# A change to a kernel

A Trainium2 kernel in raw Bass. Each change is traced through the code before it is run; then its result is given, and at the end why.

## The inputs

From the reference program:

~~~python
kernel_name = 'mk_flamingo_gated_d1_seqx_r4_b8c6f4'
~~~

The reference program's inputs, by name, type and shape:

~~~text
x: float32 [128, 128, 256]
ctx_1024: float32 [128, 128, 256]
g_xattn: float32 [1]
g_ffn: float32 [1]
L0_xattn_Wq: float32 [256, 256]
L0_xattn_bq: float32 [256]
L0_xattn_Wk: float32 [256, 256]
L0_xattn_bk: float32 [256]
L0_xattn_Wv: float32 [256, 256]
L0_xattn_bv: float32 [256]
L0_xattn_Wo: float32 [256, 256]
L0_xattn_bo: float32 [256]
L0_ffn_w_gate: float32 [1024, 256]
L0_ffn_w_up: float32 [1024, 256]
L0_ffn_w_down: float32 [256, 1024]
~~~

## The kernel

This version passes the check below.

~~~python
import concourse.bass as bass
from concourse import mybir
from contextlib import ExitStack
F32 = mybir.dt.float32
F32R = mybir.dt.float32r
F16 = mybir.dt.float16
BF16 = mybir.dt.bfloat16
ALU = mybir.AluOpType
ACT = mybir.ActivationFunctionType
AX = mybir.AxisListType
P = 128
BANK = 512
HI, LO = 0, 1
TERMS = ((HI, HI), (LO, HI), (HI, LO))
Q_STACK, K_STACK = (HI, LO, HI), (HI, HI, LO)
LN_EPS = 1e-5
QUANT_MIN = 1e-5
QMAX = 127.0
ROUND16 = 1536.0
ROUND32 = 12582912.0
MASKED = -1e30
def flamingo_block(nc, x, ctx_in, g_x, g_f, wq, bq, wk, bk, wv, bv, wo, bo, w_gate, w_up, w_down, out):
    N_SEQ, T, D = x.shape
    INNER = w_gate.shape[0]
    HEADS, HD = 16, D // 16
    DC = D // P
    IC = INNER // P
    HPC = P // HD
    VW = 32
    HALF = INNER // 2
    PAIR_HD = 2 * HD
    STACK = len(TERMS) * PAIR_HD
    HB = HEADS // (2 * DC)
    PAIRS = N_SEQ // 2
    assert T == P and DC == 2 and HALF == BANK and PAIRS > 6
    SCALE = float(HD) ** -0.5
    es = ExitStack()
    with es:
        def sb(name, shape, dt=F32):
            return es.enter_context(nc.sbuf_tensor(name, shape, dt))
        def sem(name):
            return es.enter_context(nc.semaphore(name))
        psum = es.enter_context(nc.psum_tensor("psum", [P, 8 * BANK], F32))
        def bank(b, n=1):
            return psum[:, b * BANK:(b + n) * BANK]
        ident = sb("ident", [P, P])
        ident16 = sb("ident16", [P, P], F16)
        ones = sb("ones", [P, P])
        ident_b = sb("ident_b", [P, P], BF16)
        causal = sb("causal", [P, P], BF16)
        minus_half = sb("minus_half", [P, 2])
        w_t = [sb(f"w_t{n}", [P, 2, DC, D], F32R) for n in range(4)]
        wg_t = sb("wg_t", [P, DC, INNER], F16)
        wu_t = sb("wu_t", [P, DC, INNER], F16)
        wd_t = sb("wd_t", [P, IC, D], F16)
        bq_c = sb("bq_c", [P, DC])
        bk_c = sb("bk_c", [P, DC])
        bv_c = sb("bv_c", [P, DC])
        bo_b = sb("bo_b", [P, D])
        bo_eff = sb("bo_eff", [P, D])
        gates = sb("gates", [P, 2])
        tgates = sb("tgates", [P, 2])
        wabs = sb("wabs", [P, 3])
        wmean = sb("wmean", [P, 3])
        wscale = sb("wscale", [P, 3])
        cst = sb("cst", [P, 4])
        x_in = sb("x_in", [P, 2, D])
        c_in = sb("c_in", [P, 2, D])
        xb = sb("xb", [P, 3, 2, D])
        xn = sb("xn", [P, 2, D])
        xn_t = sb("xn_t", [P, 2, DC, 2 * P], F32R)
        c_t = sb("c_t", [P, 2, DC, 2 * P], F32R)
        q_t = sb("q_t", [P, 2, DC, 2, P], F32R)
        k_t = sb("k_t", [P, 2, DC, 2, P], F32R)
        q_stk = [sb(f"q_stk{n}", [STACK, HB, DC, 2, P], F32R) for n in range(2)]
        k_stk = [sb(f"k_stk{n}", [STACK, 2, HB, DC, 2, P], F32R) for n in range(2)]
        v_sb = sb("v_sb", [P, 2, 2, HEADS, VW])
        o_t = sb("o_t", [P, 2, DC, P], F32R)
        row_max = sb("row_max", [P, HEADS])
        row_rcp = sb("row_rcp", [P, HEADS])
        x1 = sb("x1", [P, 2, D])
        xq_t = sb("xq_t", [P, DC, P], F16)
        st1 = sb("st1", [P, 2, 6])
        mv1 = sb("mv1", [P, 2, 2])
        ln1 = sb("ln1", [P, 2, 3])
        st2 = sb("st2", [P, 6])
        mv2 = sb("mv2", [P, 2])
        ln2 = sb("ln2", [P, 4])
        sm = sb("sm", [P, 2, 16])
        (X_MAX, X_SCALE, X_RCP, X_FACTOR, G_FACTOR, H_OWN, H_MAX, H_SCALE, H_RCP, H_FACTOR, Y_FACTOR) = range(11)
        def row(scales, parity, column):
            return scales[:, parity, column:column + 1]
        X_V = x.rearrange("(n s) t d -> n t s d", s=2)
        C_V = ctx_in.rearrange("(n s) t d -> n t s d", s=2)
        x_ld, c_ld = sem("x_ld"), sem("c_ld")
        w_in = [sem(f"w_in{n}") for n in range(4)]
        g_in = [sem(f"g_in{n}") for n in range(3)]
        b_in, gates_in = sem("b_in"), sem("gates_in")
        made = sem("made")
        zeroed, vz = sem("zeroed"), sem("vz")
        w_tr = sem("w_tr")
        w_hi = sem("w_hi")
        w_lo = sem("w_lo")
        tg_done = sem("tg_done")
        bvb_done = sem("bvb_done")
        wof_done = sem("wof_done")
        bo_mm = sem("bo_mm")
        dset = sem("dset")
        abs_done = sem("abs_done")
        abs_mm = sem("abs_mm")
        g_rnd, tern = sem("g_rnd"), sem("tern")
        g_tr = sem("g_tr")
        g_ev = sem("g_ev")
        setup = ExitStack()
        def tmp(name, shape, dt=F32):
            return setup.enter_context(nc.sbuf_tensor(name, shape, dt))
        zeros = tmp("zeros", [P, P])
        w_nat = tmp("w_nat", [P, 4, DC, D])
        wo_f = tmp("wo_f", [P, DC, D])
        g_nat = tmp("g_nat", [P, 3, 2 * INNER])
        g_tern = tmp("g_tern", [P, 3, 2 * INNER], F16)
        bv_b = tmp("bv_b", [P, DC, P])
        with nc.Block() as block:
            @block.sync
            def _(sp):
                for n, w in enumerate((wq, wk)):
                    rows = w.rearrange("(h c e) i -> c e h i", h=HB, c=DC)
                    for c in range(DC):
                        sp.dma_start(w_nat[:, n, c, :], rows[c]).then_inc(w_in[n], 16)
                for n, w in ((2, wv), (3, wo)):
                    sp.dma_start(w_nat[:, n], w.rearrange("(c p) i -> p c i", p=P)).then_inc(w_in[n], 32)
                for n, w in enumerate((w_gate, w_up)):
                    sp.dma_start(g_nat[:, n, :].rearrange("p (c i) -> p c i", i=D),
                                 w.rearrange("(c p) i -> p c i", p=P)).then_inc(g_in[n], 16)
                sp.dma_start(g_nat[:, 2, :].rearrange("p (c i) -> p c i", i=INNER),
                             w_down.rearrange("(c p) i -> p c i", p=P)).then_inc(g_in[2], 16)
                sp.dma_start(c_in[:, :, :], C_V[0]).then_inc(c_ld, 32)
                sp.dma_start(x_in[:, :, :], X_V[0]).then_inc(x_ld, 32)
            @block.scalar
            def _(act):
                for n, g in enumerate((g_x, g_f)):
                    act.dma_start(gates[:, n:n + 1], g.rearrange("(a d) -> a d", a=1).to_broadcast((P, 1))).then_inc(gates_in, 16)
                with nc.allow_non_contiguous_dma(reason="a few hundred bias values"):
                    for dst, src in ((bq_c, bq), (bk_c, bk)):
                        rows = src.rearrange("(h c e one) -> c e h one", h=HB, c=DC, one=1)
                        for c in range(DC):
                            act.dma_start(dst[:, c:c + 1], rows[c]).then_inc(b_in, 16)
                    act.dma_start(bv_c[:, :], bv.rearrange("(c p) -> p c", p=P)).then_inc(b_in, 16)
                act.dma_start(bo_b[:, :], bo.rearrange("(a d) -> a d", a=1).to_broadcast((P, D))).then_inc(b_in, 16)
                act.wait_ge(gates_in, 2 * 16)
                nc.scalar.activation(tgates[:, :], gates[:, :], ACT.Tanh).then_inc(tg_done, 1)
                act.wait_ge(tg_done, 1)
                for n in range(4):
                    act.wait_ge(w_tr, n + 1)
                    nc.scalar.activation(w_t[n][:, HI].rearrange("p c o -> p (c o)"), bank(n), ACT.Identity,
                                         scale=(SCALE, 1.0, 1.0, tgates[:, 0:1])[n]).then_inc(w_hi, 1)
                for n in range(3):
                    act.wait_ge(g_rnd, n + 1)
                    nc.scalar.activation(g_tern[:, n, :], g_nat[:, n, :], ACT.Copy, bias=-ROUND32).then_inc(tern, 1)
            @block.gpsimd
            def _(pool):
                nc.gpsimd.memset(ones[:, :], 1.0).then_inc(made, 1)
                pool.wait_ge(made, 1)
                nc.gpsimd.affine_select(out=ident[:, :], in_=ones[:, :], compare_op=ALU.is_equal, fill=0.0, base=0,
                                        pattern=[[1, P]], channel_multiplier=-1).then_inc(made, 1)
                pool.wait_ge(made, 2)
                nc.gpsimd.tensor_copy(ident16[:, :], ident[:, :]).then_inc(made, 1)
                nc.gpsimd.memset(minus_half[:, :], -0.5)
                nc.gpsimd.tensor_copy(ident_b[:, :], ident[:, :])
                nc.gpsimd.memset(zeros[:, :], 0.0).then_inc(zeroed, 1)
                pool.wait_ge(zeroed, 1)
                nc.gpsimd.affine_select(out=causal[:, :], in_=zeros[:, :], compare_op=ALU.is_ge, fill=MASKED, base=0,
                                        pattern=[[-1, P]], channel_multiplier=1)
                for n in range(2):
                    nc.gpsimd.memset(k_stk[n][:, :, :, :, :, :].bitcast(F32), 0.0)
                nc.gpsimd.memset(v_sb[:, :, :, :, HD:VW], 0.0).then_inc(vz, 1)
                pool.wait_ge(vz, 1)
                nc.gpsimd.memset(v_sb[:, :, :, :, HD:HD + 1], 1.0).then_inc(vz, 1)
                pool.wait_ge(vz, 2)
            @block.tensor
            def _(pe):
                pe.wait_ge(made, 3)
                for n in range(4):
                    pe.wait_ge(w_in[n], 32)
                    for ic in range(DC):
                        for oc in range(DC):
                            at = n * BANK + ic * D + oc * P
                            last = nc.tensor.transpose(psum[:, at:at + P], w_nat[:, n, oc, ic * P:(ic + 1) * P], ident[:, :])
                    last.then_inc(w_tr, 1)
                pe.wait_ge(abs_done, 3)
                nc.tensor.matmul(bank(5)[:, 0:3], ones[:, :], wabs[:, :], start=True, stop=True).then_inc(abs_mm, 1)
                pe.wait_ge(bvb_done, 1)
                pe.wait_ge(wof_done, 1)
                for ic in range(DC):
                    last = nc.tensor.matmul(bank(4)[:, 0:D], bv_b[:, ic, :], wo_f[:, ic, :], start=ic == 0, stop=ic == DC - 1)
                last.then_inc(bo_mm, 1)
                for n in range(3):
                    pe.wait_ge(tern, n + 1)
                    if n == 1:
                        pe.wait_ge(w_lo, 4)
                        pe.wait_ge(wof_done, 1)
                    b0 = (6, 0, 2)[n]
                    dst = bank(b0, 2).bitcast(F16)
                    for k in range(IC):
                        for c in range(DC):
                            if n < 2:
                                src, at = g_tern[:, n, k * D + c * P:k * D + (c + 1) * P], c * INNER + k * P
                            else:
                                src, at = g_tern[:, n, c * INNER + k * P:c * INNER + (k + 1) * P], k * D + c * P
                            last = nc.tensor.transpose(dst[:, at:at + P], src, ident16[:, :])
                    last.then_inc(g_tr, 1)
            @block.vector
            def _(dve):
                steps = [0]
                def link(ins):
                    steps[0] += 1
                    ins.then_inc(dset, 1)
                    dve.wait_ge(dset, steps[0])
                def sum_abs(n):
                    dve.wait_ge(g_in[n], 16)
                    nc.vector.tensor_reduce(out=wabs[:, n:n + 1], in_=g_nat[:, n, :], axis=AX.X, op=ALU.add,
                                            apply_absolute_value=True).then_inc(abs_done, 1)
                def low_part(n):
                    dve.wait_ge(w_hi, n + 1)
                    lo, hi = (w_t[n][:, part].rearrange("p c o -> p (c o)") for part in (LO, HI))
                    nc.vector.scalar_tensor_tensor(out=lo, in0=bank(n), scalar=(SCALE, 1.0, 1.0, tgates[:, 0:1])[n],
                                                   in1=hi.bitcast(F32), op0=ALU.mult, op1=ALU.subtract).then_inc(w_lo, 1)
                sum_abs(0)
                low_part(0)
                low_part(1)
                sum_abs(1)
                low_part(2)
                low_part(3)
                nc.vector.tensor_scalar(wo_f[:, :, :].rearrange("p c o -> p (c o)"), bank(3), tgates[:, 0:1], None,
                                        ALU.mult).then_inc(wof_done, 1)
                dve.wait_ge(b_in, 6 * 16)
                nc.vector.tensor_copy(bv_b[:, :, :], bv_c[:, :].unsqueeze(2).to_broadcast((P, DC, P))).then_inc(bvb_done, 1)
                sum_abs(2)
                dve.wait_ge(abs_mm, 1)
                link(nc.vector.tensor_scalar(wmean[:, :], bank(5)[:, 0:3], 1.0 / (INNER * D), QUANT_MIN, ALU.mult, ALU.max))
                link(nc.vector.reciprocal(wscale[:, :], wmean[:, :]))
                link(nc.vector.tensor_scalar(cst[:, 0:1], wmean[:, 0:1], 0.5 / QMAX, None, ALU.mult))
                link(nc.vector.tensor_scalar(cst[:, 1:2], cst[:, 0:1], wmean[:, 1:2], 1.0 / QMAX, ALU.mult, ALU.mult))
                link(nc.vector.tensor_scalar(cst[:, 2:3], wmean[:, 2:3], tgates[:, 1:2], 1.0 / QMAX, ALU.mult, ALU.mult))
                for n in range(3):
                    v = g_nat[:, n, :]
                    link(nc.vector.tensor_scalar(v, v, wscale[:, n:n + 1], 1.0, ALU.mult, ALU.min))
                    nc.vector.tensor_scalar(v, v, -1.0, ROUND32, ALU.max, ALU.add).then_inc(g_rnd, 1)
                nc.vector.tensor_scalar(bq_c[:, :], bq_c[:, :], SCALE, None, ALU.mult)
                dve.wait_ge(bo_mm, 1)
                nc.vector.scalar_tensor_tensor(out=bo_eff[:, :], in0=bo_b[:, :], scalar=tgates[:, 0:1],
                                               in1=bank(4)[:, 0:D], op0=ALU.mult, op1=ALU.add)
                for n, dst in enumerate((wg_t, wu_t, wd_t)):
                    dve.wait_ge(g_tr, n + 1)
                    nc.vector.tensor_copy(dst[:, :, :].rearrange("p a b -> p (a b)"),
                                          bank((6, 0, 2)[n], 2).bitcast(F16)).then_inc(g_ev, 1)
                dve.wait_ge(g_ev, 3)
        setup.close()
        x_f = sb("x_f", [P, DC * 2 * P])
        c_f = sb("c_f", [P, DC * 2 * P])
        q_f = sb("q_f", [P, DC * 2 * P])
        k_f = sb("k_f", [P, DC * 2 * P])
        s_low = sb("s_low", [P, HEADS, P])
        prob_t = sb("prob_t", [P, HEADS, P])
        o_raw = sb("o_raw", [P, 4 * P])
        o_n = sb("o_n", [P, D])
        xc = sb("xc", [P, D])
        xq = sb("xq", [P, D], F16)
        th = sb("th", [P, 2, HALF])
        gu = sb("gu", [P, 2, HALF])
        h = sb("h", [P, 2, HALF])
        hq = sb("hq", [P, INNER], F16)
        h_t = sb("h_t", [P, INNER], F16)
        y = sb("y", [P, 2, D])
        k_ld, q_ld = sem("k_ld"), sem("q_ld")
        y_st = [sem("y_st0"), sem("y_st1")]
        ctx_cp, k_cp, xn_cp, q_cp = sem("ctx_cp"), sem("k_cp"), sem("xn_cp"), sem("q_cp")
        ctx_tr, ctx_hi, ctx_lo = sem("ctx_tr"), sem("ctx_hi"), sem("ctx_lo")
        ln1_st = sem("ln1_st")
        ln1_ag = sem("ln1_ag")
        ln1_sm = sem("ln1_sm")
        ln1_rs = sem("ln1_rs")
        xn_ok = sem("xn_ok")
        xn_tr, xn_hi, xn_lo = sem("xn_tr"), sem("xn_hi"), sem("xn_lo")
        k_mm, k_hi, k_lo = sem("k_mm"), sem("k_hi"), sem("k_lo")
        q_mm, q_hi, q_lo = sem("q_mm"), sem("q_hi"), sem("q_lo")
        v_mm, v_ok = sem("v_mm"), sem("v_ok")
        xb_ok = sem("xb_ok")
        s_mm = [sem("s_mm0"), sem("s_mm1")]
        s_max = [sem("s_max0"), sem("s_max1")]
        s_sub = [sem("s_sub0"), sem("s_sub1")]
        p_tr = [sem("p_tr0"), sem("p_tr1")]
        p_ok = [sem("p_ok0"), sem("p_ok1")]
        pv_mm = [sem("pv_mm0"), sem("pv_mm1")]
        o_ok = sem("o_ok")
        on_tr, on_rc, on_ok = sem("on_tr"), sem("on_rc"), sem("on_ok")
        ot_tr, ot_hi, ot_lo = sem("ot_tr"), sem("ot_hi"), sem("ot_lo")
        xo_mm, x1_ok = sem("xo_mm"), sem("x1_ok")
        ln2_st, ln2_ag, ln2_sm, ln2_rs, xc_ok = sem("ln2_st"), sem("ln2_ag"), sem("ln2_sm"), sem("ln2_rs"), sem("xc_ok")
        x_max_ok, x_scale_ok, x_rcp_ok, x_factor_ok = sem("x_row_max"), sem("x_row_scale"), sem("x_row_rcp"), sem("x_row_factor")
        xq_ok, xq_tr, xqt_ok = sem("xq_ok"), sem("xq_tr"), sem("xqt_ok")
        gu_mm = [sem("gu_mm0"), sem("gu_mm1")]
        th_ok = [sem("th_ok0"), sem("th_ok1")]
        gu_ok = [sem("gu_ok0"), sem("gu_ok1")]
        h_ok = [sem("h_ok0"), sem("h_ok1")]
        gs_ok = sem("gs_ok")
        h_own_ok, h_max_ok, h_scale_ok, h_rcp_ok, h_factor_ok, y_factor_ok = (
            sem(n) for n in ("h_own", "h_row_max", "h_row_scale", "h_row_rcp", "h_row_factor", "y_factor"))
        hq_ok, h_tr, ht_ok = sem("hq_ok"), sem("h_tr"), sem("ht_ok")
        dn_mm, y_ok = sem("dn_mm"), sem("y_ok")
        S_B = [bank(0, 2), bank(2, 2)]
        GATE, UP = bank(4), bank(5)
        DOWN = bank(7)[:, 0:D]
        XQ16 = bank(4).bitcast(F16)
        T16 = bank(5).bitcast(F16)
        IN_T, B6, B7 = bank(4), bank(6), bank(7)
        OT_PS, XO_PS = bank(6)[:, 0:D], bank(7)[:, D:2 * D]
        def wait(eng, s, value):
            if not isinstance(value, int) or value > 0:
                eng.wait_ge(s, value)
        class Section:
            def __init__(self, i, s):
                t = 2 * i + s
                self.s, self.t, self.even = s, t, 2 * i
                self.proj = i + 1 + s
                self.projects = 0 <= self.proj < PAIRS
                self.more = 0 <= self.proj and self.proj + 1 < PAIRS
                self.spread = 0 <= i + 1 < PAIRS
                self.norm = s == 1 and 0 <= i + 2 < PAIRS
                self.attn = 0 <= t < N_SEQ
                self.outp = 1 <= t <= N_SEQ
                self.ffn = 2 <= t < N_SEQ + 2
                self.down = 3 <= t < N_SEQ + 3
                self.ahead = 0 <= t + 1 < N_SEQ
            def tile(self, back):
                return self.t + 1 - back
            def pair(self, back):
                return 2 * (self.proj + 1 - back)
        def walk(eng, body):
            for i in range(-2, PAIRS + 2):
                for s in range(2):
                    body(Section(i, s))
        with nc.Block() as block:
            @block.sync
            def _(sp):
                def load_x(c):
                    sp.wait_ge(xn_ok, c.pair(0))
                    sp.wait_ge(xb_ok, c.pair(0))
                    sp.dma_start(x_in[:, :, :], X_V[c.proj + 1]).then_inc(x_ld, 32)
                def load_ctx(c):
                    sp.wait_ge(ctx_tr, c.pair(0))
                    sp.dma_start(c_in[:, :, :], C_V[c.proj + 1]).then_inc(c_ld, 32)
                def spread_k(c):
                    p = c.even // 2 + 1
                    sp.wait_ge(k_hi, 2 * p + 2)
                    sp.wait_ge(k_lo, 2 * p + 2)
                    wait(sp, s_mm[1], 2 * p - 2)
                    for n, part in enumerate(K_STACK):
                        for a in range(2):
                            at = n * PAIR_HD + a * HD
                            sp.dma_start(k_stk[p % 2][at:at + HD, a].rearrange("e h c s k -> e h (c s k)").bitcast(F32),
                                         k_t[64 * a:64 * a + 64, part].rearrange("p c s k -> p (c s k)").bitcast(F32)
                                         ).then_inc(k_ld, 16)
                def spread_q(c):
                    p = c.even // 2 + 1
                    sp.wait_ge(q_hi, 2 * p + 2)
                    sp.wait_ge(q_lo, 2 * p + 2)
                    wait(sp, s_mm[1], 2 * p - 2)
                    for n, part in enumerate(Q_STACK):
                        sp.dma_start(q_stk[p % 2][n * PAIR_HD:(n + 1) * PAIR_HD].rearrange("e h c s q -> e h (c s q)").bitcast(F32),
                                     q_t[:, part].rearrange("p c s q -> p (c s q)").bitcast(F32)).then_inc(q_ld, 16)
                def store(c):
                    sp.wait_ge(y_ok, c.tile(3))
                    sp.dma_start(out[c.t - 3], y[:, 1 - c.s, :]).then_inc(y_st[1 - c.s], 32)
                def body(c):
                    if c.spread:
                        if c.s == 0:
                            spread_k(c)
                        else:
                            spread_q(c)
                    if c.s == 1 and c.more:
                        load_ctx(c)
                    if c.down:
                        store(c)
                    if c.s == 0 and c.more:
                        load_x(c)
                walk(sp, body)
                for s in range(2):
                    sp.wait_ge(y_st[s], 32 * PAIRS)
            @block.tensor
            def _(pe):
                def scores(t, half):
                    p, s = t // 2, t % 2
                    wait(pe, p_ok[half], t)
                    for b in range(2):
                        nc.tensor.matmul(S_B[half][:, b * BANK:(b + 1) * BANK], ident_b[:, :],
                                         causal[:, :].unsqueeze(1).to_broadcast((P, 4, P)),
                                         start=True, stop=False, skip_group_check=True)
                    pe.wait_ge(k_ld, 6 * 16 * (p + 1))
                    pe.wait_ge(q_ld, 3 * 16 * (p + 1))
                    for g in range(4):
                        h, c = (4 * half + g) // DC, g % DC
                        last = nc.tensor.matmul(S_B[half][:, 2 * g * P:(2 * g + 2) * P], q_stk[p % 2][:, h, c, s, :],
                                                k_stk[p % 2][:, :, h, c, s, :],
                                                start=False, stop=g % 2 == 1, skip_group_check=True)
                    last.then_inc(s_mm[half], 1)
                def shifted_t(c, half):
                    pe.wait_ge(s_sub[half], c.tile(0))
                    for n in range(HPC):
                        last = nc.tensor.transpose(S_B[half][:, n * P:(n + 1) * P], s_low[:, HPC * half + n, :], ident[:, :])
                    last.then_inc(p_tr[half], 1)
                def values(c, half):
                    if half == 0:
                        pe.wait_ge(v_ok, c.even + 2)
                        if c.projects:
                            pe.wait_ge(q_cp if c.s == 0 else k_cp, c.pair(0))
                    pe.wait_ge(p_ok[half], c.tile(0))
                    for n in range(HPC * half, HPC * (half + 1)):
                        g, j = n // 4, n % 4
                        last = nc.tensor.matmul(B6[VW * j:VW * (j + 1), g * P:(g + 1) * P], v_sb[:, (c.t // 2) % 2, c.s, n, :],
                                                prob_t[:, n, :], start=True, stop=True)
                    last.then_inc(pv_mm[half], 1)
                def out_natural(c):
                    pe.wait_ge(o_ok, c.tile(1))
                    for g in range(4):
                        last = nc.tensor.transpose(B6[:, g * P:(g + 1) * P], o_raw[:, g * P:(g + 1) * P], ident[:, :])
                    last.then_inc(on_tr, 1)
                def out_t(c):
                    pe.wait_ge(on_ok, c.tile(1))
                    for ic in range(DC):
                        last = nc.tensor.transpose(OT_PS[:, ic * P:(ic + 1) * P], o_n[:, ic * P:(ic + 1) * P], ident[:, :])
                    last.then_inc(ot_tr, 1)
                def out_proj(c):
                    pe.wait_ge(ot_hi, c.tile(1))
                    pe.wait_ge(ot_lo, c.tile(1))
                    wait(pe, y_ok, c.tile(3))
                    n = 0
                    for ic in range(DC):
                        for a, w in TERMS:
                            last = nc.tensor.matmul(XO_PS, o_t[:, a, ic, :], w_t[3][:, w, ic, :],
                                                    start=n == 0, stop=n == 3 * DC - 1)
                            n += 1
                    last.then_inc(xo_mm, 1)
                def inputs_t(c):
                    if c.s == 1:
                        pe.wait_ge(c_ld, 16 * c.pair(0))
                        src, done = c_in, ctx_tr
                    else:
                        pe.wait_ge(xn_ok, c.pair(0))
                        src, done = xn, xn_tr
                    if c.ffn:
                        pe.wait_ge(xqt_ok, c.tile(2))
                    for ic in range(DC):
                        for s in range(2):
                            at = ic * 2 * P + s * P
                            last = nc.tensor.transpose(IN_T[:, at:at + P], src[:, s, ic * P:(ic + 1) * P], ident[:, :])
                    last.then_inc(done, 2)
                def project_qk(c):
                    src, n_w, done = (c_t, 1, k_mm) if c.s == 1 else (xn_t, 0, q_mm)
                    for s_ in (ctx_hi, ctx_lo) if c.s == 1 else (xn_hi, xn_lo):
                        pe.wait_ge(s_, c.pair(0))
                    if c.outp:
                        pe.wait_ge(ot_lo, c.tile(1))
                    for oc in range(DC):
                        n = 0
                        for ic in range(DC):
                            for a, w in TERMS:
                                last = nc.tensor.matmul(B6[:, oc * 2 * P:(oc + 1) * 2 * P],
                                                        w_t[n_w][:, w, ic, oc * P:(oc + 1) * P], src[:, a, ic, :],
                                                        start=n == 0, stop=n == 3 * DC - 1)
                                n += 1
                    last.then_inc(done, 2)
                def project_v(c):
                    if c.outp:
                        pe.wait_ge(x1_ok, c.tile(1))
                    for s in range(2):
                        n = 0
                        for ic in range(DC):
                            for a, w in TERMS:
                                last = nc.tensor.matmul(B7[:, s * D:(s + 1) * D], c_t[:, a, ic, s * P:(s + 1) * P],
                                                        w_t[2][:, w, ic, :], start=n == 0, stop=n == 3 * DC - 1)
                                n += 1
                    last.then_inc(v_mm, 2)
                def gate_up(c, half):
                    if half == 0:
                        pe.wait_ge(xqt_ok, c.tile(2))
                        wait(pe, ht_ok, c.tile(3))
                        if c.projects:
                            pe.wait_ge(ctx_cp if c.s == 1 else xn_cp, c.pair(0))
                    else:
                        pe.wait_ge(h_ok[0], c.tile(2))
                    for dst, w in ((GATE, wg_t), (UP, wu_t)):
                        for ic in range(DC):
                            last = nc.tensor.matmul(dst, xq_t[:, ic, :], w[:, ic, half * HALF:(half + 1) * HALF],
                                                    start=ic == 0, stop=ic == DC - 1)
                    last.then_inc(gu_mm[half], 1)
                def hidden_t(c):
                    pe.wait_ge(hq_ok, c.tile(3))
                    for k in range(IC):
                        last = nc.tensor.transpose(T16[:, k * P:(k + 1) * P], hq[:, k * P:(k + 1) * P], ident16[:, :])
                    last.then_inc(h_tr, 1)
                def down(c):
                    pe.wait_ge(ht_ok, c.tile(3))
                    pe.wait_ge(x1_ok, min(c.tile(2), N_SEQ))
                    if c.s == 1 and c.spread:
                        pe.wait_ge(v_ok, c.even + 4)
                    for k in range(IC):
                        last = nc.tensor.matmul(DOWN, h_t[:, k * P:(k + 1) * P], wd_t[:, k, :], start=k == 0, stop=k == IC - 1)
                    last.then_inc(dn_mm, 1)
                def quant_t(c):
                    pe.wait_ge(xq_ok, c.tile(2))
                    wait(pe, h_ok[1], c.tile(3))
                    for ic in range(DC):
                        last = nc.tensor.transpose(XQ16[:, ic * P:(ic + 1) * P], xq[:, ic * P:(ic + 1) * P], ident16[:, :])
                    last.then_inc(xq_tr, 1)
                def body(c):
                    if c.ffn:
                        quant_t(c)
                    if c.attn:
                        scores(c.t, 1)
                    if c.projects:
                        inputs_t(c)
                    if c.outp:
                        out_natural(c)
                    if c.down:
                        hidden_t(c)
                    if c.outp:
                        out_t(c)
                    if c.down:
                        down(c)
                    if c.ffn:
                        gate_up(c, 0)
                    if c.outp:
                        out_proj(c)
                    if c.projects:
                        project_qk(c)
                    if c.attn:
                        shifted_t(c, 0)
                        shifted_t(c, 1)
                    if c.ffn:
                        gate_up(c, 1)
                    if c.projects and c.s == 0:
                        project_v(c)
                    if c.ahead:
                        scores(c.t + 1, 0)
                    if c.attn:
                        values(c, 0)
                        values(c, 1)
                walk(pe, body)
            @block.scalar
            def _(act):
                def shift(c):
                    act.wait_ge(s_max[1], c.tile(0))
                    wait(act, p_tr[1], c.tile(1))
                    for n in range(HPC):
                        last = nc.scalar.activation(s_low[:, HPC + n, :], S_B[1][:, n * P:(n + 1) * P], ACT.Identity,
                                                    bias=row_max[:, HPC + n:HPC + n + 1])
                    last.then_inc(s_sub[1], 1)
                def exp(c, half):
                    act.wait_ge(p_tr[half], c.tile(0))
                    wait(act, pv_mm[half], c.tile(1))
                    nc.scalar.activation(prob_t[:, HPC * half:HPC * (half + 1), :].rearrange("p h k -> p (h k)"),
                                         S_B[half], ACT.Exp).then_inc(p_ok[half], 1)
                def tanh(c, half):
                    act.wait_ge(gu_mm[half], c.tile(2))
                    if half == 0:
                        act.wait_ge(gs_ok, c.tile(2))
                    wait(act, gu_ok[half], c.tile(3))
                    nc.scalar.activation(th[:, half, :], GATE, ACT.Tanh, scale=row(sm, c.s, G_FACTOR)).then_inc(th_ok[half], 1)
                def out_t(c):
                    act.wait_ge(ot_tr, c.tile(1))
                    nc.scalar.copy(o_t[:, HI].rearrange("p c q -> p (c q)"), OT_PS).then_inc(ot_hi, 1)
                def inputs_t(c):
                    read, dst, free, done = (ctx_tr, c_f, ctx_lo, ctx_cp) if c.s == 1 else (xn_tr, x_f, xn_lo, xn_cp)
                    act.wait_ge(read, c.pair(0))
                    wait(act, free, c.pair(1))
                    nc.scalar.copy(dst[:, :], IN_T).then_inc(done, 2)
                def project_qk(c):
                    read, dst, bias, free, done = (k_mm, k_f, bk_c, k_lo, k_cp) if c.s == 1 else (q_mm, q_f, bq_c, q_lo, q_cp)
                    act.wait_ge(read, c.pair(0))
                    wait(act, free, c.pair(1))
                    for oc in range(DC):
                        cols = slice(oc * 2 * P, (oc + 1) * 2 * P)
                        nc.scalar.activation(dst[:, cols], B6[:, cols], ACT.Identity, bias=bias[:, oc:oc + 1]).then_inc(done, 1)
                def hidden_t(c):
                    act.wait_ge(h_tr, c.tile(3))
                    nc.scalar.activation(h_t[:, :], T16, ACT.Copy, bias=-ROUND16).then_inc(ht_ok, 1)
                def values(c):
                    act.wait_ge(pv_mm[1], c.tile(0))
                    wait(act, on_tr, c.tile(1))
                    nc.scalar.copy(o_raw[:, :], B6).then_inc(o_ok, 1)
                def project_v(c):
                    act.wait_ge(v_mm, c.pair(0))
                    wait(act, pv_mm[1], 2 * c.proj - 2)
                    nc.scalar.copy(v_sb[:, c.proj % 2, :, :, 0:HD].rearrange("p s h d -> p (s h) d"),
                                   B7.rearrange("p (a d) -> p a d", d=HD)).then_inc(v_ok, 2)
                def quant_t(c):
                    act.wait_ge(xq_tr, c.tile(2))
                    nc.scalar.activation(xq_t[:, :, :].rearrange("p c t -> p (c t)"), XQ16[:, 0:D], ACT.Copy,
                                         bias=-ROUND16).then_inc(xqt_ok, 1)
                def body(c):
                    if c.ffn:
                        quant_t(c)
                    if c.projects:
                        inputs_t(c)
                    if c.down:
                        hidden_t(c)
                    if c.outp:
                        out_t(c)
                    if c.attn:
                        shift(c)
                    if c.ffn:
                        tanh(c, 0)
                    if c.projects:
                        project_qk(c)
                    if c.attn:
                        exp(c, 0)
                    if c.ffn:
                        tanh(c, 1)
                    if c.attn:
                        exp(c, 1)
                    if c.projects and c.s == 0:
                        project_v(c)
                    if c.attn:
                        values(c)
                walk(act, body)
            @block.vector
            def _(dve):
                def top(c, half):
                    dve.wait_ge(s_mm[half], c.tile(0))
                    wait(dve, s_sub[half], c.tile(1))
                    nc.vector.tensor_reduce(out=row_max[:, HPC * half:HPC * (half + 1)],
                                            in_=S_B[half].rearrange("p (h k) -> p h k", k=P), axis=AX.X,
                                            op=ALU.max, negate=True).then_inc(s_max[half], 1)
                def shift(c):
                    dve.wait_ge(s_max[0], c.tile(0))
                    wait(dve, p_tr[0], c.tile(1))
                    nc.vector.tensor_tensor(s_low[:, 0:HPC, :], S_B[0].rearrange("p (h k) -> p h k", k=P),
                                            row_max[:, 0:HPC].unsqueeze(2).to_broadcast((P, HPC, P)), ALU.add).then_inc(s_sub[0], 1)
                def out_natural(c):
                    dve.wait_ge(on_tr, c.tile(1))
                    on = B6.rearrange("p (h w) -> p h w", w=VW)
                    nc.vector.reciprocal(row_rcp[:, :], on[:, :, HD]).then_inc(on_rc, 1)
                    dve.wait_ge(on_rc, c.tile(1))
                    wait(dve, ot_tr, c.tile(2))
                    nc.vector.tensor_tensor(o_n[:, :].rearrange("p (h d) -> p h d", d=HD), on[:, :, 0:HD],
                                            row_rcp[:, :].unsqueeze(2).to_broadcast((P, HEADS, HD)), ALU.mult).then_inc(on_ok, 1)
                def gated(c, half):
                    dve.wait_ge(th_ok[half], c.tile(2))
                    wait(dve, h_ok[half], c.tile(3))
                    nc.vector.scalar_tensor_tensor(out=gu[:, half, :], in0=th[:, half, :], scalar=1.0, in1=UP,
                                                   op0=ALU.add, op1=ALU.mult).then_inc(gu_ok[half], 1)
                    dve.wait_ge(gu_ok[half], c.tile(2))
                    wait(dve, hq_ok, c.tile(3))
                    nc.vector.tensor_tensor(h[:, half, :], gu[:, half, :], GATE, ALU.mult).then_inc(h_ok[half], 1)
                def out_t(c):
                    dve.wait_ge(ot_hi, c.tile(1))
                    nc.vector.tensor_tensor(o_t[:, LO].rearrange("p c q -> p (c q)"), OT_PS,
                                            o_t[:, HI].rearrange("p c q -> p (c q)").bitcast(F32), ALU.subtract).then_inc(ot_lo, 1)
                def residual(c):
                    t = 1 - c.s
                    dve.wait_ge(xo_mm, c.tile(1))
                    dve.wait_ge(xb_ok, c.even + 2 * c.s)
                    wait(dve, y_ok, c.tile(3))
                    nc.vector.tensor_tensor(x1[:, t, :], XO_PS, xb[:, (c.t - 1) // 2 % 3, t, :], ALU.add).then_inc(x1_ok, 1)
                    dve.wait_ge(x1_ok, c.tile(1))
                    nc.vector.bn_stats(out=st2[:, :], in_=x1[:, t, :]).then_inc(ln2_st, 1)
                    dve.wait_ge(ln2_st, c.tile(1))
                    wait(dve, ln2_rs, c.tile(2))
                    nc.vector.bn_aggr(out=mv2[:, :], in_=st2[:, :]).then_inc(ln2_ag, 1)
                    dve.wait_ge(ln2_ag, c.tile(1))
                    nc.vector.tensor_scalar(ln2[:, 0:1], mv2[:, 0:1], -1.0, None, ALU.mult)
                    nc.vector.tensor_scalar(ln2[:, 1:2], mv2[:, 1:2], LN_EPS, None, ALU.add).then_inc(ln2_sm, 1)
                def row_scales(c):
                    t = 1 - c.s
                    dve.wait_ge(xc_ok, c.tile(1))
                    dve.wait_ge(ln2_rs, c.tile(1))
                    nc.vector.tensor_reduce(out=row(sm, t, X_MAX), in_=xc[:, :], axis=AX.X, op=ALU.max,
                                            apply_absolute_value=True).then_inc(x_max_ok, 1)
                    dve.wait_ge(x_max_ok, c.tile(1))
                    wait(dve, h_own_ok, c.tile(3))
                    nc.vector.tensor_scalar(row(sm, t, X_SCALE), row(sm, t, X_MAX), ln2[:, 2:3], QUANT_MIN,
                                            ALU.mult, ALU.max).then_inc(x_scale_ok, 1)
                    dve.wait_ge(x_scale_ok, c.tile(1))
                    nc.vector.reciprocal(row(sm, t, X_RCP), row(sm, t, X_SCALE)).then_inc(x_rcp_ok, 1)
                    dve.wait_ge(x_rcp_ok, c.tile(1))
                    nc.vector.tensor_scalar(row(sm, t, X_FACTOR), row(sm, t, X_RCP), ln2[:, 2:3], QMAX,
                                            ALU.mult, ALU.mult).then_inc(x_factor_ok, 1)
                def hidden_scales(c):
                    t = c.s
                    dve.wait_ge(h_ok[1], c.tile(2))
                    nc.vector.tensor_reduce(out=row(sm, t, H_MAX), in_=h[:, :, :].rearrange("p a b -> p (a b)"), axis=AX.X, op=ALU.max,
                                            apply_absolute_value=True).then_inc(h_max_ok, 1)
                    dve.wait_ge(h_own_ok, c.tile(2))
                    dve.wait_ge(h_max_ok, c.tile(2))
                    wait(dve, y_factor_ok, c.tile(4))
                    nc.vector.tensor_scalar(row(sm, t, H_SCALE), row(sm, t, H_MAX), row(sm, t, H_OWN), QUANT_MIN,
                                            ALU.mult, ALU.max).then_inc(h_scale_ok, 1)
                    dve.wait_ge(h_scale_ok, c.tile(2))
                    nc.vector.reciprocal(row(sm, t, H_RCP), row(sm, t, H_SCALE)).then_inc(h_rcp_ok, 1)
                    dve.wait_ge(h_rcp_ok, c.tile(2))
                    nc.vector.tensor_scalar(row(sm, t, H_FACTOR), row(sm, t, H_RCP), row(sm, t, H_OWN), QMAX,
                                            ALU.mult, ALU.mult).then_inc(h_factor_ok, 1)
                def result(c):
                    t = 1 - c.s
                    dve.wait_ge(dn_mm, c.tile(3))
                    dve.wait_ge(y_factor_ok, c.tile(3))
                    wait(dve, y_st[t], 32 * ((c.t - 3) // 2))
                    nc.vector.scalar_tensor_tensor(out=y[:, t, :], in0=DOWN, scalar=row(sm, t, Y_FACTOR), in1=x1[:, t, :],
                                                   op0=ALU.mult, op1=ALU.add).then_inc(y_ok, 1)
                def norm_stats(c):
                    dve.wait_ge(x_ld, 16 * c.pair(0))
                    wait(dve, ln1_ag, c.pair(1))
                    for s in range(2):
                        nc.vector.bn_stats(out=st1[:, s, :], in_=x_in[:, s, :]).then_inc(ln1_st, 1)
                def first_norm(c):
                    wait(dve, xn_ok, c.pair(1))
                    dve.wait_ge(ln1_st, c.pair(0))
                    for s in range(2):
                        nc.vector.bn_aggr(out=mv1[:, s, :], in_=st1[:, s, :]).then_inc(ln1_ag, 1)
                    dve.wait_ge(ln1_ag, c.pair(0))
                    nc.vector.tensor_scalar(ln1[:, :, 0], mv1[:, :, 0], -1.0, None, ALU.mult)
                    nc.vector.tensor_scalar(ln1[:, :, 1], mv1[:, :, 1], LN_EPS, None, ALU.add).then_inc(ln1_sm, 2)
                def body(c):
                    if c.attn:
                        top(c, 0)
                        shift(c)
                    if c.outp:
                        out_natural(c)
                    if c.attn:
                        top(c, 1)
                    if c.norm:
                        norm_stats(c)
                    if c.outp:
                        out_t(c)
                    if c.down:
                        result(c)
                    if c.outp:
                        residual(c)
                    if c.ffn:
                        gated(c, 0)
                    if c.norm:
                        first_norm(c)
                    if c.outp:
                        row_scales(c)
                    if c.ffn:
                        gated(c, 1)
                        hidden_scales(c)
                walk(dve, body)
            @block.gpsimd
            def _(pool):
                def add_bias(c):
                    pool.wait_ge(x_ld, 16 * c.pair(0))
                    wait(pool, x1_ok, 2 * c.proj - 4)
                    for s in range(2):
                        nc.gpsimd.tensor_tensor(xb[:, c.proj % 3, s, :], x_in[:, s, :], bo_eff[:, :], ALU.add).then_inc(xb_ok, 1)
                def first_norm(c):
                    pool.wait_ge(ln1_sm, c.pair(0))
                    nc.gpsimd.tensor_tensor(ln1[:, :, 2], ln1[:, :, 1], minus_half[:, :], ALU.pow).then_inc(ln1_rs, 2)
                    pool.wait_ge(ln1_rs, c.pair(0))
                    wait(pool, xn_tr, c.pair(1))
                    for s in range(2):
                        nc.gpsimd.tensor_scalar(xn[:, s, :], x_in[:, s, :], ln1[:, s, 0:1], ln1[:, s, 2:3],
                                                ALU.add, ALU.mult).then_inc(xn_ok, 1)
                def centre(c):
                    t = 1 - c.s
                    pool.wait_ge(ln2_sm, c.tile(1))
                    wait(pool, x_factor_ok, c.tile(2))
                    nc.gpsimd.tensor_scalar(xc[:, :], x1[:, t, :], ln2[:, 0:1], 1.0, ALU.add, ALU.mult).then_inc(xc_ok, 1)
                    nc.gpsimd.tensor_tensor(ln2[:, 2:3], ln2[:, 1:2], minus_half[:, 0:1], ALU.pow).then_inc(ln2_rs, 1)
                def quantise(c):
                    t = 1 - c.s
                    pool.wait_ge(x_factor_ok, c.tile(1))
                    wait(pool, xq_tr, c.tile(2))
                    nc.gpsimd.tensor_scalar(xq[:, :], xc[:, :], row(sm, t, X_FACTOR), ROUND16, ALU.mult, ALU.add).then_inc(xq_ok, 1)
                    pool.wait_ge(x_scale_ok, c.tile(1))
                    wait(pool, th_ok[1], c.tile(3))
                    wait(pool, h_factor_ok, c.tile(3))
                    nc.gpsimd.tensor_scalar(row(sm, t, G_FACTOR), row(sm, t, X_SCALE), cst[:, 0:1], 1.0,
                                            ALU.mult, ALU.mult).then_inc(gs_ok, 1)
                    nc.gpsimd.tensor_scalar(row(sm, t, H_OWN), row(sm, t, X_SCALE), row(sm, t, X_SCALE), cst[:, 1:2],
                                            ALU.mult, ALU.mult).then_inc(h_own_ok, 1)
                def quantise_hidden(c):
                    pool.wait_ge(h_factor_ok, c.tile(2))
                    wait(pool, h_tr, c.tile(3))
                    nc.gpsimd.tensor_scalar(hq[:, :], h[:, :, :].rearrange("p a b -> p (a b)"), row(sm, c.s, H_FACTOR), ROUND16,
                                            ALU.mult, ALU.add).then_inc(hq_ok, 1)
                    wait(pool, y_ok, c.tile(4))
                    nc.gpsimd.tensor_scalar(row(sm, c.s, Y_FACTOR), row(sm, c.s, H_SCALE), cst[:, 2:3], 1.0,
                                            ALU.mult, ALU.mult).then_inc(y_factor_ok, 1)
                def split(whole, parts, hi_ok, lo_ok, c):
                    hi, lo = parts
                    nc.gpsimd.tensor_scalar(hi, whole, 1.0, 0.0, ALU.mult, ALU.add).then_inc(hi_ok, 2)
                    pool.wait_ge(hi_ok, c.pair(0))
                    nc.gpsimd.tensor_tensor(lo, whole, hi.bitcast(F32), ALU.subtract).then_inc(lo_ok, 2)
                def split_inputs(c):
                    if c.s == 1:
                        pool.wait_ge(ctx_cp, c.pair(0))
                        wait(pool, v_mm, c.pair(1))
                        whole, dst, hi_ok, lo_ok = c_f, c_t, ctx_hi, ctx_lo
                    else:
                        pool.wait_ge(xn_cp, c.pair(0))
                        whole, dst, hi_ok, lo_ok = x_f, xn_t, xn_hi, xn_lo
                    split(whole[:, :], [dst[:, n].rearrange("p c q -> p (c q)") for n in (HI, LO)], hi_ok, lo_ok, c)
                def split_qk(c):
                    if c.s == 1:
                        pool.wait_ge(k_cp, c.pair(0))
                        wait(pool, k_ld, 6 * 16 * c.proj)
                        whole, dst, hi_ok, lo_ok = k_f, k_t, k_hi, k_lo
                    else:
                        pool.wait_ge(q_cp, c.pair(0))
                        wait(pool, q_ld, 3 * 16 * c.proj)
                        whole, dst, hi_ok, lo_ok = q_f, q_t, q_hi, q_lo
                    split(whole[:, :], [dst[:, n].rearrange("p c s q -> p (c s q)") for n in (HI, LO)], hi_ok, lo_ok, c)
                def body(c):
                    if c.projects:
                        split_inputs(c)
                    if c.outp:
                        centre(c)
                    if c.norm:
                        first_norm(c)
                    if c.projects and c.s == 0:
                        add_bias(c)
                    if c.outp:
                        quantise(c)
                    if c.ffn:
                        quantise_hidden(c)
                    if c.projects:
                        split_qk(c)
                walk(pool, body)
_INS = ['x', 'ctx_1024', 'g_xattn', 'g_ffn', 'L0_xattn_Wq', 'L0_xattn_bq', 'L0_xattn_Wk', 'L0_xattn_bk', 'L0_xattn_Wv',
        'L0_xattn_bv', 'L0_xattn_Wo', 'L0_xattn_bo', 'L0_ffn_w_gate', 'L0_ffn_w_up', 'L0_ffn_w_down']
def kernel(**inputs):
    import numpy as np
    import concourse.bacc as bacc
    from concourse.bass_utils import run_bass_kernel_spmd as run
    nc = bacc.Bacc("TRN2", target_bir_lowering=False, num_devices=1)
    arrays, args = {}, []
    for name in _INS:
        a = np.ascontiguousarray(inputs[name])
        arrays[f"in_{name}"] = a
        args.append(nc.dram_tensor(f"in_{name}", a.shape, mybir.dt.from_np(a.dtype), kind="ExternalInput").ap())
    out = nc.dram_tensor("out", inputs["x"].shape, F32, kind="ExternalOutput").ap()
    flamingo_block(nc, *args, out)
    r = run(nc, [arrays], core_ids=[0])
    return r.results[0]["out"]
~~~

## The check

Each version is built for the chip and then run in the instruction-level simulator with its race detector on. The run must end, and the outputs must be finite and agree with the reference within bounds. A version can fail by a data race, a semaphore race, a deadlock, NaN or inf, wrong values, a read of memory that it has not written, or a refusal by the build. The simulator fills memory that was never written with NaN and refuses most reads of bytes that still belong to an earlier tile.

## Change 1, to the kernel above

~~~diff
--- before.py
+++ after.py
@@ -28,6 +28,7 @@
     HPC = P // HD
     VW = 32
     HALF = INNER // 2
+    KB = P // 2
     PAIR_HD = 2 * HD
     STACK = len(TERMS) * PAIR_HD
     HB = HEADS // (2 * DC)
@@ -46,8 +47,8 @@
         ident = sb("ident", [P, P])
         ident16 = sb("ident16", [P, P], F16)
         ones = sb("ones", [P, P])
-        ident_b = sb("ident_b", [P, P], BF16)
-        causal = sb("causal", [P, P], BF16)
+        late_q = sb("late_q", [P, 2, 2, KB], BF16)
+        causal = sb("causal", [P, 2, KB], BF16)
         minus_half = sb("minus_half", [P, 2])
         w_t = [sb(f"w_t{n}", [P, 2, DC, D], F32R) for n in range(4)]
         wg_t = sb("wg_t", [P, DC, INNER], F16)
@@ -97,7 +98,7 @@
         g_in = [sem(f"g_in{n}") for n in range(3)]
         b_in, gates_in = sem("b_in"), sem("gates_in")
         made = sem("made")
-        zeroed, vz = sem("zeroed"), sem("vz")
+        zeroed, masks, vz = sem("zeroed"), sem("masks"), sem("vz")
         w_tr = sem("w_tr")
         w_hi = sem("w_hi")
         w_lo = sem("w_lo")
@@ -116,6 +117,9 @@
             return setup.enter_context(nc.sbuf_tensor(name, shape, dt))
         zeros = tmp("zeros", [P, P])
         w_nat = tmp("w_nat", [P, 4, DC, D])
+        past = tmp("past", [P, 2, KB])
+        same = tmp("same", [P, 2, KB])
+        last_row = tmp("last_row", [P, 2, KB])
         wo_f = tmp("wo_f", [P, DC, D])
         g_nat = tmp("g_nat", [P, 3, 2 * INNER])
         g_tern = tmp("g_tern", [P, 3, 2 * INNER], F16)
@@ -166,11 +170,30 @@
                 pool.wait_ge(made, 2)
                 nc.gpsimd.tensor_copy(ident16[:, :], ident[:, :]).then_inc(made, 1)
                 nc.gpsimd.memset(minus_half[:, :], -0.5)
-                nc.gpsimd.tensor_copy(ident_b[:, :], ident[:, :])
                 nc.gpsimd.memset(zeros[:, :], 0.0).then_inc(zeroed, 1)
                 pool.wait_ge(zeroed, 1)
-                nc.gpsimd.affine_select(out=causal[:, :], in_=zeros[:, :], compare_op=ALU.is_ge, fill=MASKED, base=0,
-                                        pattern=[[-1, P]], channel_multiplier=1)
+                def put(out, in_, op, fill, base, step):
+                    return nc.gpsimd.affine_select(out=out, in_=in_, compare_op=op, fill=fill, base=base,
+                                                   pattern=[[step, KB]], channel_multiplier=1)
+                z = zeros[:, 0:KB]
+                put(same[:, 0, :], z, ALU.not_equal, 1.0, 0, -1)
+                put(last_row[:, 0, :], z, ALU.not_equal, 1.0, 1 - KB, 0)
+                put(past[:, 0, :], z, ALU.is_ge, MASKED, 0, -1)
+                put(past[:, 1, :], z, ALU.is_ge, MASKED, -KB, -1)
+                nc.gpsimd.memset(late_q[:, 0, 1, :], 0.0).then_inc(masks, 1)
+                pool.wait_ge(masks, 1)
+                put(same[:, 1, :], same[:, 0, :], ALU.not_equal, 1.0, -KB, -1)
+                put(last_row[:, 1, :], last_row[:, 0, :], ALU.not_equal, 1.0, 1 - P, 0)
+                nc.gpsimd.tensor_copy(past[KB:P, 0, :], past[KB:P, 1, :]).then_inc(masks, 1)
+                pool.wait_ge(masks, 2)
+                nc.gpsimd.tensor_copy(late_q[:, 0, 0, :], same[:, 1, :])
+                nc.gpsimd.tensor_copy(late_q[:, 1, 0, :], last_row[:, 1, :])
+                put(same[:, 0, :], same[:, 1, :], ALU.not_equal, 0.0, 1 - KB, 0)
+                nc.gpsimd.tensor_copy(causal[:, 0, :], past[:, 0, :])
+                put(past[:, 1, :], past[:, 0, :], ALU.not_equal, MASKED, 1 - KB, 0).then_inc(masks, 1)
+                pool.wait_ge(masks, 3)
+                put(late_q[:, 1, 1, :], same[:, 0, :], ALU.not_equal, 0.0, 1 - P, 0)
+                put(causal[:, 1, :], past[:, 1, :], ALU.not_equal, MASKED, 1 - P, 0)
                 for n in range(2):
                     nc.gpsimd.memset(k_stk[n][:, :, :, :, :, :].bitcast(F32), 0.0)
                 nc.gpsimd.memset(v_sb[:, :, :, :, HD:VW], 0.0).then_inc(vz, 1)
@@ -392,10 +415,14 @@
                 def scores(t, half):
                     p, s = t // 2, t % 2
                     wait(pe, p_ok[half], t)
-                    for b in range(2):
-                        nc.tensor.matmul(S_B[half][:, b * BANK:(b + 1) * BANK], ident_b[:, :],
-                                         causal[:, :].unsqueeze(1).to_broadcast((P, 4, P)),
-                                         start=True, stop=False, skip_group_check=True)
+                    for j in range(2):
+                        for b in range(2):
+                            rows = slice(KB * b, KB * (b + 1))
+                            dst = S_B[half][:, b * BANK:(b + 1) * BANK].rearrange("p (h k) -> p h k", k=P)
+                            nc.tensor.matmul(dst[:, :, KB * j:KB * (j + 1)],
+                                             late_q[rows, j, :, :].rearrange("p a b -> p (a b)"),
+                                             causal[rows, j, :].unsqueeze(1).to_broadcast((KB, 4, KB)),
+                                             start=j == 0, stop=False, skip_group_check=True)
                     pe.wait_ge(k_ld, 6 * 16 * (p + 1))
                     pe.wait_ge(q_ld, 3 * 16 * (p + 1))
                     for g in range(4):
~~~

### Trace

1. The diff, hunk by hunk.
- `KB = P // 2` = 64 is added.
- `ident_b` is removed; `late_q` [128, 2, 2, 64] bf16 is added; `causal` becomes [128, 2, 64] bf16.
- The semaphore `masks` is added.
- Setup tiles `past`, `same`, `last_row`, each [128, 2, 64] fp32, are added.
- The GpSimd setup builds the masks with `put` (`affine_select`), a memset and copies, in stages split by `masks` 1, 2, 3.
- `scores` writes the mask with four K=64 matmuls (j, b) into the two banks of `S_B[half]` (banks 0,1 or 2,3); `start=j == 0`.

2. Space. `late_q` takes 512 B per partition, `causal` stays at 256 B, `ident_b` frees 256 B, and the setup tiles add 1536 B until `setup.close()`. The growth is small.

3. Meaning of `put`. The old `causal` line uses `is_ge`, `pattern=[[-1, P]]`, `channel_multiplier=1`, and has to keep 0 where p − k ≥ 0. So the input is kept where `base + p + step·k` compared with 0 is true, and `fill` is written elsewhere. With k in 0..63, stage 1 gives:
- `same[:,0]`: 1 at p = k.
- `last_row[:,0]`: base −63, step 0, so 1 on row 63.
- `past[:,0]`: MASKED where p < k.
- `past[:,1]`: MASKED where p − 64 < k.
- `late_q[:,0,1,:]` = 0.

Stage 2:
- `same[:,1]`: 1 at p = k and at p = k + 64, an identity in each half of the partitions.
- `last_row[:,1]`: 1 on rows 63 and 127.
- `past[64:128,0]` ← `past[64:128,1]`. With r = p mod 64, `past[:,0]` is now MASKED where r < k in both halves. The start partition is 64 on both sides.

Stage 3:
- `late_q[:,0,0]` = identity per half; `late_q[:,1,0]` = 1 on r = 63.
- `same[:,0]` = the identity with row 63 zeroed.
- `causal[:,0]` = `past[:,0]`.
- `past[:,1]` = `past[:,0]` with row 63 all MASKED.

Stage 4: `late_q[:,1,1]` additionally zeroes row 127; `causal[:,1]` additionally masks row 127. All four slices of `late_q` and both of `causal` are written in full.

4. Do the products give the causal mask? out[q, k] = Σ_r late_q[r, q] · causal[r, k], with q = a·64 + b.
- j = 0 (keys 0..63): for q < 64 the identity picks `causal[q,0,k]`, MASKED where q < k. For q ≥ 64 the weights are 0, so 0 · (−1e30) = 0. Right.
- j = 1 (keys 64..127): for q < 64 the weight sits on r = 63, which is all MASKED. For q = 64 + r', r' < 63, row r' is picked, MASKED where r' < k − 64. For q = 127 the column of weights is all zero, giving 0, and the last query sees every key. Right.

−1e30 is finite in bf16, and each output has at most one non-zero term. The values agree with the old mask.

5. Ordering on GpSimd in setup. Is a read or overwrite left without a wait? `zeros` is read after `wait_ge(zeroed, 1)`. Stage 2 reads `same[:,0]`, `last_row[:,0]`, `past[KB:P,1]` and overwrites `past[KB:P,0]`, all after `wait_ge(masks, 1)`. Stage 3 reads `same[:,1]`, `last_row[:,1]`, `past[:,0]` and overwrites `same[:,0]` and `past[:,1]`, whose readers are in stage 2, behind `wait_ge(masks, 2)`. Inside stage 3, `past[:,0]` is only read and each write goes to its own slice. Stage 4 reads `same[:,0]` and `past[:,1]` after `wait_ge(masks, 3)`. Each increment sits on the last instruction of its stage, one at a time, and each wait comes before the next increment, so `masks` runs 1, 2, 3 with no ambiguity. The Trainium skill, "GPSIMD Engine Reference", gives each Q7 core its own 16 partitions and a FIFO, and none of these instructions crosses partitions. The stage 4 writes are followed by `wait_ge(vz, 2)` and the end of the block, before TensorE reads them. This closes.

6. PSUM written-bits. j = 0, b = 0 has `start=True`: it clears the bits of the whole bank on all four quadrants (128 output partitions) and writes columns 0..63, 128..191, 256..319, 384..447. j = 1 has `start=False` and writes columns 64..127 and the like, where the bits are clear, so it overwrites. After that all 512 columns have their bits set, and the score matmuls (`start=False`, g = 0,1 into the first bank, g = 2,3 into the second) add. The bank b = 1 behaves the same. The wait `wait(pe, p_ok[half], t)` still precedes the first write; no wait was removed.

7. Row tiles, among the four mask matmuls. For b = 0 both operands start at partition 0, for b = 1 both start at 64; the tile rows match. The issue order is (rows 0..63, first bank), (rows 64..127, second bank), (0..63, first), (64..127, second). The Trainium skill, "PSUM — Partial Sum Buffer", says that different row tiles may not access one bank at the same time and that software has to synchronise them. Here each row tile has its own bank, and the two writes into one bank come from the same row tile.

8. Row tiles, against the neighbours. The next matmuls have K = `STACK` = 96, rows 0..95. g = 0 writes the first bank right behind the matmul on rows 64..127, which writes the second bank: no shared bank. Could g = 2, into the second bank, overlap the (j=1, b=1) matmul? It uses rows 0..95, which share rows 64..95 with that matmul, and g = 0 and g = 1 lie between them. The measured collision is between different row tiles of one tiling mode, which run side by side on disjoint rows; these rows are not disjoint. Before `scores(c.t, 1)` stands `quant_t` (bank 4, full 128 rows); before `scores(c.t + 1, 0)` stands `gate_up` (banks 4, 5) or `project_v` (bank 7). None shares a bank with 0..3. The earlier writers of those banks, `shifted_t`, are behind `p_tr` and then `p_ok`. On the first trip, i = −1, s = 1, `scores(0, 0)` waits on nothing for `p_ok`, and banks 0,1 were last read in setup, closed by `wait_ge(g_ev, 3)`. On a middle trip, t = 5, `p_ok[half] ≥ 5` means the `exp` of sequence 4 has finished reading. The last trip is alike. How the race detector classes a 96-row matmul following a 64-row tile in one bank, the Trainium skill does not say.

9. Legality. The stationary operand is [64, 128] bf16, contiguous after `p a b -> p (a b)`. The moving operand is [64, 4, 64] with a zero step, of the form used before, 256 columns. The output is [128, 4, 64] fp32 with steps 128 and 1 inside one bank, under the 512 limit; a strided output sets bits only on the columns it addresses, which step 6 relies on. `not_equal` as `compare_op` and a pattern step of 0 are new; whether the builder accepts them is not in the printed lines. The fp32 input with bf16 output in stage 4 is the same cast that the old `causal` line made.

10. Weighing. The mask values are right, every new byte is written before it is read, and the semaphore counts are unambiguous. No fault is certain on any schedule. The riskiest new access is the `start=False` overwrite of columns 64..127 from a row tile; it is closed by `start=j == 0` and by `rows` and `dst` both following `b`, so that each row tile keeps its own bank. The remaining risks are a bank conflict reported between the 64-row and 96-row matmuls, then a refusal of the step 0 pattern. The version is expected to pass.

Verdict before the run: it passes the check (chance of passing: 72 in 100).

### Result

The version failed with a data race.

~~~text
RaceCondition: Serialization hazard (Pool instruction with Q7 core 4 reading SBUF partitions 64-79 then Pool instruction with Q7 core 0 reading SBUF partitions 64-79): the earlier instruction is Pool instruction #17 and engine Pool is only synchronized with Pool instructions through #15 when the current instruction issues; two Q7 cores both reading, or both writing, the same 16 SBUF partitions at the same time can corrupt data and hang the Pool engine (seen on trn2 hardware). Make the Pool engine wait for the earlier instruction's completion before it issues the current one.
Earlier instruction:
I-117 :  PL TensorScalarAffineSelect out=[dt.float32@last_row_set+64:[[128, 128], [1, 64]]] in=[R[Pool_val_1065353216_118], dt.float32@last_row_set:[[128, 128], [1, 64]]] base=-127 pattern=[[0, 64]] channel_multiplier=1 compare_op=AluOpType.not_equal fill_value=nan 
Current instruction:
I-120 :  PL TensorCopy out=[dt.float32@past_set+8192:[[128, 64], [1, 64]]] in=[dt.float32@past_set+8256:[[128, 64], [1, 64]]]  update:S[masks]++1
~~~

## Trying a fix

The copy `past[KB:P, 0, :]` from `past[KB:P, 1, :]` starts at partition 64, so its core 0 reads partitions 64-79. The affine_select in front of it, `put(last_row[:, 1, :], ...)`, starts at partition 0, so its core 4 reads the same 64-79. That is Pool instruction #17 and I-117; the copy is I-120. The last wait before both is `wait_ge(masks, 1)`, which covers work through #15, likely the `late_q` memset. The `put` on `same[:, 1, :]` is unwaited too. Change 1 added this half-range copy. Step 5 looked only for data that crosses partitions, not for cores counted from the operand's start. The copy needs a wait on the preceding `put`. Behind it, stage 3 already waits for the copy, with its counts moved up by one. No other Pool operand in setup starts off partition 0.

~~~diff
--- before.py
+++ after.py
@@ -184,7 +184,8 @@
                 pool.wait_ge(masks, 1)
                 put(same[:, 1, :], same[:, 0, :], ALU.not_equal, 1.0, -KB, -1)
-                put(last_row[:, 1, :], last_row[:, 0, :], ALU.not_equal, 1.0, 1 - P, 0)
+                put(last_row[:, 1, :], last_row[:, 0, :], ALU.not_equal, 1.0, 1 - P, 0).then_inc(masks, 1)
+                pool.wait_ge(masks, 2)
                 nc.gpsimd.tensor_copy(past[KB:P, 0, :], past[KB:P, 1, :]).then_inc(masks, 1)
-                pool.wait_ge(masks, 2)
+                pool.wait_ge(masks, 3)
                 nc.gpsimd.tensor_copy(late_q[:, 0, 0, :], same[:, 1, :])
                 nc.gpsimd.tensor_copy(late_q[:, 1, 0, :], last_row[:, 1, :])
@@ -192,5 +193,5 @@
                 nc.gpsimd.tensor_copy(causal[:, 0, :], past[:, 0, :])
                 put(past[:, 1, :], past[:, 0, :], ALU.not_equal, MASKED, 1 - KB, 0).then_inc(masks, 1)
-                pool.wait_ge(masks, 3)
+                pool.wait_ge(masks, 4)
                 put(late_q[:, 1, 1, :], same[:, 0, :], ALU.not_equal, 0.0, 1 - P, 0)
                 put(causal[:, 1, :], past[:, 1, :], ALU.not_equal, MASKED, 1 - P, 0)
~~~

The copy now issues only after the full-range `put` calls have completed, and the full-range reads of stage 3 only after the copy. `masks` rises 1, 2, 3, 4, each increment behind the wait for the one before, so no count is ambiguous and none is unreachable. No space or value changes. The first fault may have hidden a complaint about the 64-row mask matmuls in front of the 96-row ones; their rows overlap within each bank, so that risk is modest. Chance of passing: 85 in 100.

The patched version passed the check.

The run confirms that the added wait closes the hazard and that no other fault in the version trips the check; the patched version was not run on a chip. It cures the fault. It gives up the overlap of the full-range `put` calls with the copy and keeps all of the change. One word of the cause is false: step 5 did not look "only for data that crosses partitions", since it also checked byte reads and overwrites.

## Why change 1 failed

The deciding rule comes from the message: two Q7 cores may not both read, or both write, the same 16 SBUF partitions at once. It holds even where no bytes are shared.

Before the change, every GpSimd compute operand started at partition 0, so a given core always met the same partitions and its own queue kept them apart.

The message reports corruption and hangs on trn2; a chip was not run.

The trace in hindsight. Step 5 went wrong at "This closes". That "none of these instructions crosses partitions" is true of the data, but the step assumed that the fixed mapping of cores also holds for an instruction that starts at partition 64, although step 3 had noted "The start partition is 64 on both sides". Step 10's "No fault is certain on any schedule" fell with it.

Step 8's neighbours are incomplete: before `scores(2, 0)` stands `shifted_t(c, 1)`, on banks 2 and 3, still not shared with `S_B[0]`. Before `scores(0, 0)` stands `project_qk` (bank 6), before `scores(0, 1)` stands `scores(0, 0)` (banks 0 and 1), and before `scores(1, 1)` stands `values(c, 1)` (bank 6), because `quant_t` runs only from t = 2; none of these shares a bank with what follows. The two risks named last, the bank conflict and the step 0 pattern, stand unchanged in the patched version, and the check accepted them.

To carry over. Where the operands of two GpSimd compute instructions start at different partitions, count the cores from each start. If two different cores then both read, or both write, the same 16 partitions, check for a completion wait between the two instructions, even when they touch different tensors.
